# A change to a kernel

A Trainium2 kernel in raw Bass. Each change is traced through the code before it is run; then its result is given, and at the end why.

## The inputs

From the reference program:

~~~python
kernel_name = 'mk_adaln_d2_jaxref_r8_f7e1dc'
~~~

The reference program's inputs, by name, type and shape:

~~~text
L0_attn_hidden_states: float32 [2, 1024, 256]
L0_attn_in_proj_w: float32 [1024, 256]
L0_attn_conv_w: float32 [512, 4]
L0_attn_conv_b: float32 [512]
L0_attn_x_proj_w: float32 [48, 512]
L0_attn_dt_proj_w: float32 [512, 16]
L0_attn_dt_proj_b: float32 [512]
L0_attn_A_log: float32 [512, 16]
L0_attn_D: float32 [512]
L0_attn_out_proj_w: float32 [256, 512]
L0_ffn_router_w: float32 [8, 256]
L0_ffn_gate_w: float32 [8, 688, 256]
L0_ffn_up_w: float32 [8, 688, 256]
L0_ffn_down_w: float32 [8, 256, 688]
L0_c: float32 [2, 256]
L0_wmod: float32 [256, 1536]
L1_attn_Wq: float32 [3, 256, 256]
L1_attn_Wk: float32 [3, 256, 256]
L1_attn_Wv: float32 [3, 256, 256]
L1_attn_fc_w: float32 [256, 256]
L1_attn_fc_b: float32 [256]
L1_ffn_norm1_w: float32 [256]
L1_ffn_norm2_w: float32 [256]
L1_ffn_wq: float32 [256, 2048]
L1_ffn_wk: float32 [256, 512]
L1_ffn_wv: float32 [256, 512]
L1_ffn_wo: float32 [2048, 256]
L1_ffn_gate_w: float32 [256, 8]
L1_ffn_w1: float32 [8, 256, 512]
L1_ffn_w3: float32 [8, 256, 512]
L1_ffn_w2: float32 [8, 512, 256]
L1_c: float32 [2, 256]
L1_wmod: float32 [256, 1536]
~~~

## The kernel

This version passes the check below. Parts that the changes do not touch are left out, as marked.

~~~python
from contextlib import ExitStack, contextmanager
import numpy as np
import concourse.bass as bass
from concourse import mybir
P = 128
F32 = mybir.dt.float32
BF16 = mybir.dt.bfloat16
F32R = mybir.dt.float32r
I32 = mybir.dt.int32
U32 = mybir.dt.uint32
ALU = mybir.AluOpType
ACT = mybir.ActivationFunctionType
AX_X = mybir.AxisListType.X
B, L, D = 2, 1024, 256
NT = B * L // P
TB = L // P
KC = D // P
EPS = 1e-5
DI, NS, DTR, DC = 512, 16, 16, 4
CD = DI // P
EXP = 8
# ... lines 22 to 28 left out
        self.eng, self.sem, self.base, self.n = eng, sem, 0, 0
# ... lines 30 to 51 left out
def dve_rstd(dve, own, src, nrm, g, turn, rms, landed=None):
    st, mean, var, sd, rstd, t = nrm
    for j in range(NT):
        if landed is not None and j % 4 == 0:
            dve.wait_ge(landed[j // 4], 16)
# ... lines 57 to 81 left out
def over(ap, n):
    p, d = ap.shape
    return ap.rearrange("p (a d) -> p a d", a=1).to_broadcast([p, n, d])
def modvec(mod, b, which):
    return mod[:, ds(b), ds(which * D, D)].rearrange("p a d -> p (a d)")
def modulation(nc, g, c_in, wmod, c_next, wmod_next, hidden, ident_in):
    ctx = ExitStack()
    with ctx:
        sb = lambda n, s, d=F32: ctx.enter_context(nc.sbuf_tensor(f"m_{n}", s, d))
        def sem(n):
            s = ctx.enter_context(nc.semaphore(f"m_{n}"))
            g.spent.append(s)
            return s
# ... lines 95 to 97 left out
        s_c, s_w, s_io, s_silu = [sem("c0"), sem("c1")], [sem("w0"), sem("w1")], [sem("x"), sem("ident")], sem("silu")
        s_mm, s_raw, s_own, s_row, s_rowed, s_fit, s_kept = (sem(n) for n in ("mm", "raw", "own", "row", "rowed", "fit", "kept"))
        mod, ps = g.mod, g.ps
        block = ctx.enter_context(nc.Block())
        @block.sync
        def _(sp):
# ... lines 104 to 111 left out
            sp.dma_start(g.ident[:, :], ident_in).then_inc(s_io[1], 16)
# ... lines 113 to 118 left out
        def _(act):
# ... lines 120 to 123 left out
            for b in range(B):
                act.wait_ge(s_mm, b + 1)
                act.activation(mod[:, b, :], ps[:, 4 * b:4 * b + 3, :].rearrange("p a n -> p (a n)"),
                               ACT.Copy).then_inc(s_raw, 1)
            for n, bank in enumerate((3, 7, 0)):
                act.wait_ge(s_row, n + 1)
                act.activation(later[:, n * 512:(n + 1) * 512], ps[0:B, bank, :], ACT.Copy).then_inc(s_rowed, 1)
# ... lines 131 to 168 left out
def mamba(nc, g, w_in, conv_w, conv_b, xproj, dtw, dtb, a_log, dskip, w_out):
    ctx = ExitStack()
    with ctx:
        sb = lambda n, s, d=F32: ctx.enter_context(nc.sbuf_tensor(f"mb_{n}", s, d))
        x, mod, ps, ident, nrm = g.x, g.mod, g.ps, g.ident, g.nrm
        def sem(n):
            s = ctx.enter_context(nc.semaphore(f"mb_{n}"))
            g.spent.append(s)
            return s
        st, mean, var, sd, rstd, t_unused = nrm
        BK = B * CD
        NIT = BK * NS
        bb, dg = sb("bb", [P, NS, L]), sb("dg", [P, NS, L])
        ud = sb("ud", [P, 2, 2, L])
        xz, h, dbx, hts = sb("xz", [P, 2, L]), sb("h", [P, 2, L]), sb("dbx", [P, 2, L]), sb("hts", [P, 2, L])
        cw, cb, db, dsk = sb("cw", [P, CD, DC]), sb("cb", [P, CD]), sb("db", [P, CD]), sb("dsk", [P, CD])
        am = sb("am", [P, CD, NS])
        two = lambda area: area.rearrange("p a (t d) -> p (a t) d", d=D)
        xn = [two(dg[:, 0:2, :]), two(dg[:, 4:6, :])]
        hT = [dg[:, 2:4, :], bb[:, 12:14, :]]
        win = bb[:, 14:16, :]
        xa = [[bb[:, 8 + k, :] for k in range(CD)], [dg[:, 12 + k, :] for k in range(CD)]]
# ... lines 191 to 202 stand in the diff
        wout = bb[:, 7, :].rearrange("p (k n) -> p k n", k=CD)
# ... lines 204 to 210 stand in the diff
        s_dbl, s_xd = sem("dbl"), sem("xd")
        s_dt, s_low, s_exp, s_log, s_sp, s_u = sem("dt"), sem("low"), sem("exp"), sem("log"), sem("sp"), sem("u")
# ... lines 213 to 219 stand in the diff
        s_skip, s_gated, s_gin, s_op, s_res = sem("skip"), sem("gated"), sem("gin"), sem("op"), sem("res")
        block = ctx.enter_context(nc.Block())
        def pair(i):
            return flat(ps[:, 2 * i:2 * i + 2, :])
# ... lines 224 to 227 left out
        def _(sp):
            sp.dma_start(win, w_in.rearrange("(k p) n -> p k n", p=P)).then_inc(s_win, 16)
            loads = [(cw[:, :, :], conv_w.rearrange("(k p) n -> p k n", p=P)), (cb[:, :], conv_b), (db[:, :], dtb),
                     (dsk[:, :], dskip), (am[:, :, :], a_log.rearrange("(k p) n -> p k n", p=P)),
# ... lines 232 to 239 stand in the diff
            def spill_xa(b, k):
                sp.wait_ge(s_xa, b * CD + k + 1)
# ... lines 242 to 262 stand in the diff
                    sp.wait_ge(s_uout[0], 16 * (CD - 1))
                    sp.wait_ge(s_dtout[0], 16 * (CD - 1))
                else:
                    sp.wait_ge(s_dbx, (kk - 1) * NS)
                    sp.wait_ge(s_da, (kk - 1) * NS)
                if kk == CD:
                    sp.wait_ge(s_uout[1], 16 * CD)
                    sp.wait_ge(s_dtout[1], 16 * CD)
                sp.dma_start(ud[:, kk % 2, 0, :], d_u[kk]).then_inc(s_ud[kk % 2], 16)
                sp.dma_start(ud[:, kk % 2, 1, :], d_dt[kk]).then_inc(s_ud[kk % 2], 16)
            def load_xz(kk):
                if kk > 0:
                    sp.wait_ge(s_gated, kk)
                    sp.dma_start(d_g[kk - 1], xz[:, 0, :]).then_inc(s_gout, 16)
                    sp.wait_ge(s_gout, 16 * kk)
                sp.dma_start(xz[:, 0, :], d_xa[kk]).then_inc(s_xz, 16)
                sp.dma_start(xz[:, 1, :], d_z[kk]).then_inc(s_xz, 16)
            def load_rows(b, q):
                if b > 0:
                    sp.wait_ge(s_dbx, (b * CD - 1) * NS + 2 * q + 2)
                with nc.allow_non_contiguous_dma(reason="one row for all partitions"):
                    sp.dma_start(bb[:, 2 * q:2 * q + 2, :], d_b[b, 2 * q:2 * q + 2, :].rearrange(
                        "(a n) l -> a n l", a=1).to_broadcast([P, 2, L])).then_inc(s_bb[q], 16)
            def load_diag(b, q):
# ... lines 287 to 351 stand in the diff
                        load_diag(1, q - 1)
                    load_ud(kk + 1)
                    load_diag(1, NS // 2 - 1)
# ... lines 355 to 360 stand in the diff
            for b in range(B):
                for k in range(CD - b):
                    sp.dma_start(gt[b][k], d_g[b * CD + k]).then_inc(s_gin, 16)
            sp.wait_ge(s_gin, 16 * BK)
        @block.vector
        def _(dve):
# ... lines 367 to 372 left out
            def conv(i):
                k = i % CD
                dve.wait_ge(s_tap, i + 1)
                for tap in range(DC - 1):
                    late = DC - 1 - tap
                    ins = dve.scalar_tensor_tensor(xc[:, i % 2, late:L], pair(PAIR["x"][i])[:, 0:L - late], cw[:, k, tap:tap + 1],
                                                   xc[:, i % 2, late:L], ALU.mult, ALU.add)
# ... lines 380 to 383 left out
            def relu(i):
                dve.wait_ge(s_dt, i + 1)
                own(dve.tensor_scalar(dtv[i // CD][i % CD], pair(PAIR["dt"][i]), db[:, i % CD:i % CD + 1], 0.0, ALU.add, ALU.max))
                dve.scalar_tensor_tensor(low_v[i // CD][i % CD], dtv[i // CD][i % CD], -2.0, pair(PAIR["dt"][i]),
                                         ALU.mult, ALU.add).then_inc(s_low, 1)
            def steps(i):
                b, k = i // CD, i % CD
                dve.wait_ge(s_log, i + 1)
                own(dve.tensor_tensor(dtv[b][k], dtv[b][k], low_v[b][k], ALU.add))
                dve.sem_inc(s_sp, 1)
                dve.wait_ge(s_xaout[b], 16 * CD)
                dve.tensor_tensor(uv[b][k], dtv[b][k], xa[b][k], ALU.mult).then_inc(s_u, 1)
            normalised(0)
            dve.wait_ge(s_cols, 1)
            dve.tensor_copy(modT[:, :].rearrange("p (a b) -> p a b", b=1),
# ... lines 399 to 409 left out
            dve.tensor_copy(xd[1], flat(ps[0:80, 2 * PAIR["narrow"][1]:2 * PAIR["narrow"][1] + 2, :])).then_inc(s_xd, 1)
            for i in range(CD, BK):
                relu(i)
            for i in range(BK):
                steps(i)
            def skip(kk):
                dve.wait_ge(s_y, (kk + 1) * NS)
                dve.wait_ge(s_xz, 32 * (kk + 1))
                for half in range(2):
                    cut = slice(half * 512, (half + 1) * 512)
                    dve.scalar_tensor_tensor(xz[:, 0, cut], xz[:, 0, cut], dsk[:, kk % CD:kk % CD + 1], ps[:, 6 + half, :],
                                             ALU.mult, ALU.add).then_inc(s_skip, 1)
            for at in range(NIT):
# ... lines 423 to 430 stand in the diff
                if n == 1 and kk > 0:
                    skip(kk - 1)
            skip(BK - 1)
            dve.wait_ge(s_skip, 2 * BK)
            dve.tensor_tensor(xz[:, 0, :], xz[:, 0, :], xz[:, 1, :], ALU.mult).then_inc(s_gated, 1)
# ... lines 436 to 443 left out
        def _(act):
# ... lines 445 to 447 left out
            act.activation(am[:, :, :], am[:, :, :], ACT.Copy, scale=-1.0).then_inc(s_am, 1)
            act.wait_ge(s_modT, 1)
            def rows_of(b):
                for q in range(4):
                    act.wait_ge(s_tr, 4 * b + q + 1)
                    col = b * 2 * KC + q // 2
                    act.activation(hT[b][:, q // 2, (q % 2) * 512:(q % 2) * 512 + 512], ps[:, q if b == 0 else 2 + q % 2, :],
                                   ACT.Identity, bias=modT[:, col + KC:col + KC + 1], scale=modT[:, col:col + 1]).then_inc(s_hT, 1)
            def tap(i):
                k = i % CD
                act.wait_ge(s_ip, i + 1)
                if i >= 2:
                    act.wait_ge(s_xa, i - 1)
                act.activation(xc[:, i % 2, :], pair(PAIR["x"][i]), ACT.Identity, bias=cb[:, k:k + 1],
                               scale=cw[:, k, DC - 1:DC]).then_inc(s_tap, 1)
            def activated(i):
                act.wait_ge(s_conv, i + 1)
                act.activation(xa[i // CD][i % CD], xc[:, i % 2, :], ACT.Silu).then_inc(s_xa, 1)
# ... lines 466 to 469 left out
            def log1p(b):
                for i in range(b * CD, (b + 1) * CD):
                    act.wait_ge(s_exp, i + 1)
                    act.activation(low_v[b][i % CD], low_v[b][i % CD], ACT.Ln, bias=1.0).then_inc(s_log, 1)
# ... lines 474 to 483 stand in the diff
            tap(1)
            activated(0)
            tap(2)
            rows_of(1)
            activated(1)
            tap(3)
            activated(2)
            tap(4)
            activated(3)
            tap(5)
# ... lines 494 to 499 stand in the diff
            activated(6)
            activated(7)
            falling(0)
            falling(1)
# ... lines 504 to 507 left out
            for i in range(CD, BK):
                gate(i)
            act.wait_ge(s_am, 2)
            act.wait_ge(s_z, BK)
            def decay(at):
                kk, n = at // NS, at % NS
                if at == 0:
                    act.wait_ge(s_sp, 1)
# ... lines 516 to 522 left out
            for at in range(NIT):
                for half in range(2):
                    act.wait_ge(s_tp, 2 * at + half + 1)
                    if at >= 2:
                        act.wait_ge(s_y, at - 1)
                    act.activation(hts[:, at % 2, half * 512:(half + 1) * 512], ps[:, 4 + half, :], ACT.Copy).then_inc(s_ht, 1)
                if at + 2 < NIT:
# ... lines 530 to 536 stand in the diff
                    pool.wait_ge(s_u, 1)
                    pool.wait_ge(s_zout[1], 32)
                elif n == 0:
                    pool.wait_ge(s_ud[kk % 2], ud_landed(kk))
                if kk % CD == 0 and n % 2 == 0:
                    pool.wait_ge(s_bb[n // 2], 16 * (kk // CD + 1))
                if at >= 2:
                    pool.wait_ge(s_h, at - 1)
                pool.tensor_tensor(dbx[:, at % 2, :], ud[:, kk % 2, 0, :], bb[:, n, :], ALU.mult).then_inc(s_dbx, 1)
                if n == 3 and kk > 0:
                    pool.wait_ge(s_skip, 2 * kk)
# ... lines 548 to 554 stand in the diff
                            n = (b * 2 + q) * KC + k
                            tr = pe.transpose(ps[:, 6 + n // 4, (n % 4) * P:(n % 4 + 1) * P],
                                              mod[:, b, which * D + k * P:which * D + (k + 1) * P], ident[:, :])
                tr.then_inc(s_cols, 1)
            def turned(b):
                pe.wait_ge(s_xn, b + 1)
                for q in range(4):
                    if b > 0:
                        pe.wait_ge(s_hT, 4 + q - 1 if q >= 2 else 4)
                    for j in range(4):
                        tr = pe.transpose(ps[:, q if b == 0 else 2 + q % 2, j * P:(j + 1) * P],
                                          xn[b][:, 4 * (q % 2) + j, (q // 2) * P:(q // 2 + 1) * P], ident[:, :])
                    tr.then_inc(s_tr, 1)
            def product(b, c, at):
# ... lines 569 to 572 left out
                mm.then_inc(s_ip, 1)
# ... lines 574 to 590 left out
            def narrow(b, k):
# ... lines 592 to 594 left out
                if b == 1 and k == 0:
                    pe.wait_ge(s_conv, 7)
                pe.wait_ge(s_xa, b * CD + k + 1)
                for t in range(2):
                    mm = pe.matmul(ps[0:80, 2 * PAIR["narrow"][b] + t, :], wx[:, k, :], xa[b][k][:, t * 512:(t + 1) * 512],
# ... lines 600 to 608 stand in the diff
                    pe.wait_ge(s_conv, 8)
                elif i in (2, 3):
                    pe.wait_ge(s_low, i - 1)
                elif i in (5, 6):
                    pe.wait_ge(s_low, i - 2)
                for t in range(2):
# ... lines 615 to 621 stand in the diff
            inner(2)
            turned(1)
            inner(3)
            inner(4)
            narrow(0, 0)
            narrow(0, 1)
# ... lines 628 to 633 stand in the diff
            steps(1)
            narrow(1, 0)
            narrow(1, 1)
            steps(2)
            narrow(1, 2)
            steps(3)
            narrow(1, 3)
            for i in range(CD, BK):
                steps(i)
            for i in range(BK):
                gated(i)
            pe.wait_ge(s_z, BK)
            def turn_state(at):
                pe.wait_ge(s_h, at + 1)
                for half in range(2):
                    if at >= 1:
                        pe.wait_ge(s_ht, 2 * (at - 1) + half + 1)
                    for q in range(4):
                        c = (4 * half + q) * P
                        tr = pe.transpose(ps[:, 4 + half, q * P:(q + 1) * P], h[:, at % 2, c:c + P], ident[:, :])
# ... lines 654 to 661 stand in the diff
                        pe.wait_ge(s_skip, 2 * kk - 1 + half)
                    for q in range(4):
                        c = (4 * half + q) * P
                        mm = pe.matmul(ps[:, 6 + half, q * P:(q + 1) * P], hts[:, at % 2, c:c + P], dg[:, n, c:c + P],
                                       start=(n == 0 and q == 0), stop=(n == NS - 1), skip_group_check=True)
# ... lines 667 to 672 left out
            pe.wait_ge(s_gin, 16 * BK)
            pe.wait_ge(s_gated, BK)
# ... lines 675 to 684 left out
        self.ap, self.at = ap, 0
# ... lines 686 to 698 left out
def spread(ap, n):
    p, d = ap.shape
    return ap.rearrange("p (d a) -> p d a", a=1).to_broadcast([p, d, n])
MOE_SEMS = ("in", "acc", "rows", "pad", "own", "nrm", "xn", "wt", "cols", "modT", "res", "tr", "xT", "lg", "lgT",
# ... lines 703 to 706 left out
def moe(nc, g, layer, F, router, gate_w, up_w, down_w, hs=None, norm_w=None, out=None, ahead=()):
    ctx = ExitStack()
    with ctx:
        sb = lambda n, s, d=F32: ctx.enter_context(nc.sbuf_tensor(f"e{layer}_{n}", s, d))
        sem = lambda n: g.moe_sems[n]
        x, mod, ps, ident = g.x, g.mod, g.ps, g.ident
# ... lines 713 to 718 left out
        S = SLOT_TILES
        W = D + EXP
        RING = 4
        NG = NT // 4
        ROWS = B * L
# ... lines 724 to 763 left out
        modT = sb("modT", [P, 4 * KC]) if hs is None else None
# ... lines 765 to 771 left out
        s_cols, s_modT, s_res = sem("cols"), sem("modT"), sem("res")
        s_tr, s_xT, s_lg, s_lgT, s_bt = sem("tr"), sem("xT"), sem("lg"), sem("lgT"), sem("bt")
# ... lines 774 to 782 left out
        def _(sp):
# ... lines 784 to 814 left out
            for dst, src, landed in ahead:
                sp.dma_start(dst, src).then_inc(landed, 16)
# ... lines 817 to 841 left out
        def _(act):
# ... lines 843 to 846 left out
            for r in range(NG):
                act.wait_ge(s_tr, r + 1)
# ... lines 849 to 852 left out
                for k in range(KC):
                    if hs is None:
                        q = (r // (NG // B)) * 2 * KC + k
                        ins = act.activation(xTg[:, r % 2, k, :], ps[:, 2 * (r % 2) + k, :], ACT.Identity,
                                             bias=modT[:, q + KC:q + KC + 1], scale=modT[:, q:q + 1])
                    else:
                        ins = act.activation(xTg[:, r % 2, k, :], ps[:, 2 * (r % 2) + k, :], ACT.Copy)
                ins.then_inc(s_xT, 1)
                if r >= 1:
# ... lines 862 to 864 left out
                    act.activation(lgT[:, (r - 1) % 2, :], ps[0:EXP, 4 + (r - 1) % 2, :], ACT.Copy).then_inc(s_lgT, 1)
            act.wait_ge(s_lg, NG)
            act.wait_ge(s_bt, NG - 2)
            act.activation(lgT[:, (NG - 1) % 2, :], ps[0:EXP, 4 + (NG - 1) % 2, :], ACT.Copy).then_inc(s_lgT, 1)
# ... lines 869 to 873 left out
            act.activation(v[:, 0, :, :], oht[:, :, :], ACT.Copy, scale=p1).then_inc(s_v0, 1)
            for i in range(S):
# ... lines 876 to 882 left out
                for a in range(2):
                    n = HALF if a == 0 else NF - HALF
                    ins = act.activation(hT[:, i % 2, a * HALF * P:(a * HALF + n) * P], ps[:, 4 + a, 0:n * P], ACT.Copy)
                ins.then_inc(s_hts, 1)
        @block.tensor
        def _(pe):
            if hs is None:
                for b in range(B):
                    for q, which in enumerate((CB, SB)):
                        for k in range(KC):
                            n = (b * 2 + q) * KC + k
                            tr = pe.transpose(ps[:, 6 + n // 4, (n % 4) * P:(n % 4 + 1) * P],
                                              mod[:, b, which * D + k * P:which * D + (k + 1) * P], ident[:, :])
                tr.then_inc(s_cols, 1)
            pe.wait_ge(s_in, 16 * NIN)
            def turn(r):
# ... lines 899 to 901 left out
                for k in range(KC):
                    for t in range(4):
                        tr = pe.transpose(ps[:, 2 * (r % 2) + k, t * P:(t + 1) * P],
                                          xn[:, 4 * r + t, k * P:(k + 1) * P], ident[:, :])
                tr.then_inc(s_tr, 1)
# ... lines 907 to 913 left out
            def back(r):
# ... lines 915 to 917 left out
                for t in range(4):
                    tr = pe.transpose(ps[:, 6, (4 * r + t) * EXP:(4 * r + t + 1) * EXP], lgT[:, r % 2, t * P:(t + 1) * P],
                                      ident[0:EXP, 0:EXP])
                tr.then_inc(s_bt, 1)
# ... lines 922 to 941 left out
            def turn_x(i):
# ... lines 943 to 945 left out
                for k in range(KC):
                    tr = pe.transpose(ps[:, 7, k * P:(k + 1) * P], xin[:, i % RING, k * P:(k + 1) * P], ident[:, :])
                tr.then_inc(s_xtp, 1)
# ... lines 949 to 961 left out
            def turn_h(i):
# ... lines 963 to 965 left out
                for c, (f0, n) in enumerate(FCH):
                    a, col = (0, c) if c < HALF else (1, c - HALF)
                    tr = pe.transpose(ps[0:n, 4 + a, col * P:(col + 1) * P], hh[:, f0:f0 + n], ident[:, :])
                tr.then_inc(s_thp, 1)
# ... lines 970 to 990 left out
        def _(dve):
            own = Own(dve, s_own)
            st, mean, var, sd, rstd, t = nrm
            if hs is None:
                dve_rstd(dve, own, x, nrm, g, 1, False)
                for j in range(NT):
# ... lines 997 to 999 left out
                    if j == 3:
                        dve.wait_ge(s_cols, 1)
                        dve.tensor_copy(modT[:, :].rearrange("p (a b) -> p a b", b=1),
                                        ps[:, 6:8, :].rearrange("p a (q c) -> p (a q) c", c=P)[:, :, 0:1]).then_inc(s_modT, 1)
            else:
                norm = Norm(dve, own, g, hs)
                norm.spread(1, True)
# ... lines 1007 to 1018 left out
            if hs is None:
                for b in range(B):
                    h = xn[:, b * TB:(b + 1) * TB, 0:D]
                    dve.wait_ge(s_tr, (b + 1) * NG // B)
                    own(dve.tensor_tensor(h, h, over(mod[:, b, CB * D:(CB + 1) * D], TB), ALU.mult))
                    ins = dve.tensor_tensor(h, h, over(mod[:, b, SB * D:(SB + 1) * D], TB), ALU.add)
                ins.then_inc(s_xn, 1)
            if hs is not None:
                for r in range(NG // B, NG):
                    four = slice(4 * r, 4 * r + 4)
                    own(dve.tensor_tensor(res[:, four, :], hs[:, four, :],
                                          over(mod[:, r // (NG // B), GB * D:(GB + 1) * D], 4), ALU.mult))
# ... lines 1031 to 1036 left out
            for k in range(2):
                own(dve.tensor_reduce(top[:, k, :], byj(lg), AX_X, ALU.max))
                own(dve.tensor_tensor(tk, lg, over(top[:, k, :], EXP), ALU.is_equal))
                own(dve.tensor_tensor(tk, tk, spread(e8, NT), ALU.mult))
                own(dve.tensor_reduce(den[:, :], byj(tk), AX_X, ALU.max))
                own(dve.tensor_tensor(hot[:, k, :, :], spread(e8, NT), over(den[:, :], EXP), ALU.is_equal))
# ... lines 1043 to 1050 left out
            for k in range(2):
                own.mark(dve.tensor_tensor(wsum[:, k, :, :], hot[:, k, :, :], over(prob[:, k, :], EXP), ALU.mult))
# ... lines 1053 to 1059 left out
            own(dve.tensor_tensor(cmp, incl[:, :, NT - 1:NT].to_broadcast([P, EXP, NT]), over(row16, EXP), ALU.is_gt))
# ... lines 1061 to 1063 left out
            own(dve.scalar_tensor_tensor(slot, spread(first8[:, :], NT), float(P), posr, ALU.mult, ALU.add))
# ... lines 1065 to 1077 left out
            dve.tensor_tensor(oht[:, :, :], over(row40, 2 * NT), spread(tilef[:, :], S), ALU.is_equal).then_inc(s_oht, 1)
# ... lines 1079 to 1139 left out
class Norm:
# ... lines 1141 to 1145 left out
    def spread(self, b, rms):
        dve, own = self.dve, self.own
        st, mean, var, sd, rstd, t = self.g.nrm
        c = slice(b * TB, (b + 1) * TB)
        own.wait()
        own(dve.tensor_tensor(mean[:, c], st[:, c, 1], st[:, c, 4], ALU.add))
        own(dve.tensor_tensor(t[:, c], st[:, c, 1], st[:, c, 4], ALU.subtract))
        own(dve.scalar_tensor_tensor(t[:, c], t[:, c], 0.25, t[:, c], ALU.mult, ALU.mult))
        own(dve.tensor_tensor(var[:, c], st[:, c, 2], st[:, c, 5], ALU.add))
        own(dve.scalar_tensor_tensor(var[:, c], var[:, c], 1.0 / D, t[:, c], ALU.mult, ALU.add))
        own(dve.tensor_scalar(mean[:, c], mean[:, c], 0.5, None, ALU.mult))
        if rms:
            own(dve.tensor_tensor(t[:, c], mean[:, c], mean[:, c], ALU.mult))
            own(dve.tensor_tensor(var[:, c], var[:, c], t[:, c], ALU.add))
        dve.tensor_scalar(var[:, c], var[:, c], EPS, None, ALU.add).then_inc(self.g.s_var, 1)
# ... lines 1161 to 1174 left out
    def modulated(self, dst, j0, n, which, op):
        self.own.wait()
        h = dst[:, j0:j0 + n, :]
        ins = self.dve.tensor_tensor(h, h, over(self.g.mod[:, j0 // TB, which * D:(which + 1) * D], n), op)
        self.own(ins)
# ... lines 1180 to 1192 left out
class Ahead:
    AHEAD = 4
    def __init__(self, ctx, nc, g, hs):
        sb = lambda n, s, d=F32: ctx.enter_context(nc.sbuf_tensor(f"h_{n}", s, d))
        sem = lambda n: ctx.enter_context(nc.semaphore(f"h_{n}"))
# ... lines 1198 to 1204 left out
        at, part = 0, {}
# ... lines 1206 to 1229 left out
def attn1(nc, g, pre, fc_w, fc_b, norm_w, wq, wk, wv):
    ctx = ExitStack()
    with ctx:
        sb = lambda n, s, d=F32: ctx.enter_context(nc.sbuf_tensor(f"a1_{n}", s, d))
        sem = lambda n: ctx.enter_context(nc.semaphore(f"a1_{n}"))
        x, mod, ps, ident, hs = g.x, g.mod, g.ps, g.ident, pre.hs
# ... lines 1236 to 1248 left out
        RING = LAG + 1
# ... lines 1250 to 1321 left out
        def _(pe):
# ... lines 1323 to 1348 left out
            for t in todo:
# ... lines 1350 to 1354 left out
                if what == "flip":
                    for c in range(TB):
                        if i == 0 and c % 4 == 0:
                            pe.wait_ge(s_xn, 2 * b + c // 4 + 1)
                        tr = pe.transpose(ps[:, o + c // 4, (c % 4) * P:(c % 4 + 1) * P], rows_of(b % 2 if b < B else 1)[:, c, i * P:(i + 1) * P], ident[:, :])
                    tr.then_inc(s_unit, 1)
# ... lines 1361 to 1416 left out
        def _(act):
            def product(n):
# ... lines 1419 to 1421 left out
                act.activation(flat(wf[:, n % 4, :, :]), ps[:, product_bank(n), :], ACT.Copy, scale=1.0 if n % 2 == 0 else 1.0 / AH).then_inc(s_wf, 1)
                act.wait_ge(s_wf, n + 1)
                act.activation(wm[HI][:, n, :, :], wf[:, n % 4, :, :], ACT.Copy).then_inc(s_wh, 1)
# ... lines 1425 to 1429 left out
            def head_high(c):
                at = (slice(None), slice(None), slice(*PIECES[c]))
                act.wait_ge(s_next, 16 * 7)
                act.activation(pre.wh[HI][at], pre.w_s[at], ACT.Copy).then_inc(s_nh, 1)
            roots = {(0, 0, 3): (1, 2), (1, 0, 5): (0, 3), (1, 1, 3): (0, 4)}
            ropes = []
            def rope_high(i):
                act.wait_ge(s_turned, i + 1)
                act.activation(roped(i, HI), turned[0], ACT.Copy).then_inc(s_rh, 1)
            for t in todo:
                what, b, h, i = t
                if what == "flip":
                    act.wait_ge(s_unit, number[t] + 1)
                    act.activation(hT_of(b)[HI][:, i, :], pair(number[t]), ACT.Copy).then_inc(s_hi, 1)
                elif what == "key":
                    act.wait_ge(s_unit, number[t] + 1)
                    act.activation(kT[HI][(b * AH + h) % 2][:, i, :], pair(number[t]), ACT.Copy).then_inc(s_hi, 1)
                elif what == "val":
# ... lines 1448 to 1450 left out
                    act.activation(flat(v[:, 4 * i:4 * i + 4, :]), pair(number[t]), ACT.Copy).then_inc(s_v, 1)
                elif what == "score":
# ... lines 1453 to 1463 left out
                    act.activation(eh[HI][:, r % RING, :], e[:, r % 2, :], ACT.Copy).then_inc(s_eh, 1)
# ... lines 1465 to 1472 left out
                elif what == "evict":
                    act.wait_ge(s_av, AH * TB)
                    for q in range(TB // 2):
                        act.activation(flat(hs[:, 2 * q:2 * q + 2, :]), ps[:, 4 + q, :], ACT.Copy).then_inc(s_acc, 1)
# ... lines 1477 to 1479 left out
        def _(dve):
# ... lines 1481 to 1518 left out
            def small():
                dve.tensor_copy(pre.mask[:, :], pre.mask_f)
                dve.tensor_copy(pre.ident_b[:, :], ident[:, :]).then_inc(s_bf, 1)
# ... lines 1522 to 1578 left out
        def _(pool):
# ... lines 1580 to 1586 left out
            for t in todo:
# ... lines 1588 to 1592 left out
                elif what == "score":
# ... lines 1594 to 1598 left out
                    if (b, h, i) in ((0, 0, 4), (0, 2, 3)):
# ... lines 1600 to 1602 left out
                        pool.tensor_tensor(x[:, half, :], x[:, half, :], over(gafb, TB), ALU.add).then_inc(s_fold, 1)
# ... lines 1604 to 1612 left out
def attn2(nc, g, pre, wq, wk, wv, wo):
    ctx = ExitStack()
    with ctx:
        sb = lambda n, s, d=F32: ctx.enter_context(nc.sbuf_tensor(f"a2_{n}", s, d))
        sem = lambda n: ctx.enter_context(nc.semaphore(f"a2_{n}"))
        x, mod, ps, ident = g.x, g.mod, g.ps, g.ident
# ... lines 1619 to 1709 left out
        home, earlier, holds, at = {}, {}, {}, 0
# ... lines 1711 to 1751 left out
        def _(dve):
# ... lines 1753 to 1778 left out
            def chores(u):
                c = []
                if u == 0:
# ... lines 1782 to 1788 left out
                    c += [lambda: norm.spread(1, True), lambda: None, lambda: (norm.inverse(1, 2), dve.sem_inc(s["spare"], 1))]
# ... lines 1790 to 1892 left out
        def _(act):
            def high_weights(u, c):
# ... lines 1895 to 1897 left out
                act.activation(wh[HI][at], w_s[at], ACT.Copy).then_inc(s["whigh"], 1)
# ... lines 1899 to 1910 left out
            def high(u, i):
                a, _ = rotated(u)
                act.wait_ge(s["sum"], u * NPROJ + i + 1 - AHEAD)
                act.activation(kT[HI] if i == KEY else qT[HI][i - 1], a[:, i % 2, :], ACT.Copy).then_inc(s["high"], 1)
            for q in range(TB // 2):
                act.activation(flat(summed[:, 2 * q:2 * q + 2, :]), ps[:, 4 + q, :], ACT.Copy).then_inc(s["acc"], 1)
            turns = 0
            held, unhigh = [], []
            for n, (what, u, i, h) in enumerate(todo):
                if what == "turn":
                    k = turned[u, i, h]
                    act.wait_ge(s["tp"], k + 1)
                    act.activation(eT[:, k % ER, :], ps[:, bank[what, u, i, h], :], ACT.Copy).then_inc(s["eT"], 1)
# ... lines 1924 to 1934 left out
                elif what == "flip":
                    act.wait_ge(s["tr"], i + 1)
                    act.activation(hT[HI][:, i, :], pair(unit[what, u, i, h]), ACT.Copy).then_inc(s["hT"], 1)
                elif what == "values":
                    act.wait_ge(s["unit"], done[what, u, i, h])
                    act.activation(v[:, 4 * i:4 * i + 4, :, :].rearrange("p c a d -> p (c a d)"), pair(unit[what, u, i, h]), ACT.Copy).then_inc(s["v"], 1)
                elif what == "value" and h == i:
# ... lines 1942 to 1944 left out
                    act.activation(ao[:, rows[u, i] % 2, :, :].rearrange("p a b -> p (a b)"), ps[:, 6 + rows[u, i] % 2, :], ACT.Copy).then_inc(s["ao"], 1)
# ... lines 1946 to 1953 left out
        def _(pe):
# ... lines 1955 to 1972 left out
            for token in todo:
# ... lines 1974 to 1977 left out
                if what == "flip":
                    if i == 0:
                        pe.wait_ge(s["xn"], 1)
                    for c in range(TB):
                        tr = pe.transpose(ps[:, o + c // 4, (c % 4) * P:(c % 4 + 1) * P],
                                          x[:, c, i * P:(i + 1) * P], ident[:, :])
                    tr.then_inc(s["tr"], 1)
# ... lines 1985 to 2022 left out
                elif what == "turn":
# ... lines 2024 to 2029 left out
                    for h in range(REP):
                        tr = pe.transpose(ps[:, bank[token], h * P:(h + 1) * P], probs(i, h, j * P, (j + 1) * P), ident[:, :])
                    tr.then_inc(s["tp"], 1)
# ... lines 2033 to 2055 left out
def program(nc, d, out):
    g = Shared()
    ctx = ExitStack()
    with ctx:
        g.x = ctx.enter_context(nc.sbuf_tensor("x", [P, NT, D], F32))
        g.mod = ctx.enter_context(nc.sbuf_tensor("mod", [P, B, 6 * D], F32))
        g.ident = ctx.enter_context(nc.sbuf_tensor("ident", [P, P], F32))
        g.ps = ctx.enter_context(nc.psum_tensor("ps", [P, 8, 512], F32))
# ... lines 2064 to 2069 left out
        g.nrm = norm_buffers(lambda n, s: ctx.enter_context(nc.sbuf_tensor(n, s, F32)), "n")
# ... lines 2071 to 2077 left out
        with hsctx:
            hs = hsctx.enter_context(nc.sbuf_tensor("hs", [P, NT, D], F32))
# ... lines 2080 to 2134 left out
~~~

## The check

Each version is built for the chip and then run in the instruction-level simulator with its race detector on. The run must end, and the outputs must be finite and agree with the reference within bounds. A version can fail by a data race, a semaphore race, a deadlock, NaN or inf, wrong values, a read of memory that it has not written, or a refusal by the build. The simulator fills memory that was never written with NaN and refuses most reads of bytes that still belong to an earlier tile.

## Change 1, to the kernel above

~~~diff
--- before.py
+++ after.py
@@ -191,12 +191,12 @@
         dtv = [[ud[:, 0, 1, :]] + [bb[:, 4 + k, :] for k in range(1, CD)], [dg[:, 8 + k, :] for k in range(CD)]]
         uv = [[ud[:, 0, 0, :]] + xa[0][1:], xa[1]]
         low_v = [[bb[:, k, :] for k in range(CD)], [dg[:, 4 + k, :] for k in range(CD)]]
-        zeros = dbx[:, 0, :]
-        zr = [xz[:, 0, :], xz[:, 1, :], dbx[:, 0, :], dbx[:, 1, :], h[:, 0, :], h[:, 1, :], xz[:, 0, :], xz[:, 1, :]]
+        stage = [dbx[:, 0, :], dbx[:, 1, :], xz[:, 0, :], xz[:, 1, :]]
+        zr = [xz[:, 0, :], xz[:, 1, :], dbx[:, 0, :], dbx[:, 1, :], xz[:, 0, :], xz[:, 1, :], bb[:, 10, :], bb[:, 11, :]]
         words = ud[:, 1, :, :].rearrange("p b l -> p (b l)")
         wx = words[:, 0:CD * 80].rearrange("p (k n) -> p k n", k=CD)
         wdt = words[0:DTR, 512:512 + DI]
-        modT = sb("modT", [P, 4 * KC])
+        modT, ct = sb("modT", [P, 4 * KC]), sb("ct", [P, TB * NS])
         xc = h[:, :, :]
         xd = [hts[0:80, 0, :], hts[0:80, 1, :]]
         gt = [[bb[:, k, :] for k in range(CD)], [bb[:, 4 + k, :] for k in range(CD - 1)] + [xz[:, 0, :]]]
@@ -204,7 +204,7 @@
         tmp = h[:, 0, 0:2 * D].rearrange("p (a d) -> p a d", a=2)
         dram = lambda n, s: nc.dram_tensor(f"mb_{n}", s, F32, kind="Internal").ap()
         d_u, d_dt, d_xa, d_z, d_g = (dram(n, [BK, P, L]) for n in ("du", "ddt", "dxa", "dz", "dgat"))
-        d_b, d_c, d_dg = dram("db_rows", [B, NS, L]), dram("dc_rows", [B, NS, L]), dram("ddiag", [NS, P, L])
+        d_b, d_c, d_dg = dram("db_rows", [B, NS, L]), dram("dc_rows", [NS, L]), dram("ddiag", [NS, P, L])
         s_in, s_win, s_own, s_am = sem("in"), sem("win"), sem("own"), sem("am")
         s_cols, s_modT, s_xn, s_tr, s_hT, s_ip = sem("cols"), sem("modT"), sem("xn"), sem("tr"), sem("hT"), sem("ip")
         s_tap, s_conv, s_xa, s_z = sem("tap"), sem("conv"), sem("xa"), sem("z")
@@ -213,7 +213,8 @@
         s_zout, s_uout = [sem(f"zout{n}") for n in range(CD)], [sem("uout0"), sem("uout1")]
         s_xaout, s_dtout, s_bout = [sem("xaout0"), sem("xaout1")], [sem("dtout0"), sem("dtout1")], sem("bout")
         s_cout = sem("cout")
-        s_zero, s_zfill, s_dgout = sem("zero"), sem("zfill"), sem("dgout")
+        s_ctp, s_ct, s_dg, s_dgout = sem("ctp"), sem("ct"), sem("dg"), sem("dgout")
+        s_dgfull = [sem(f"dgfull{n}") for n in range(4)]
         s_ud, s_xz, s_gout = [sem("ud0"), sem("ud1")], sem("xz"), sem("gout")
         s_bb, s_dgin = [sem(f"bb{q}") for q in range(NS // 2)], [sem(f"dgin{q}") for q in range(NS // 2)]
         s_da, s_dbx, s_h, s_tp, s_ht, s_y = sem("da"), sem("dbx"), sem("h"), sem("tp"), sem("ht"), sem("y")
@@ -232,8 +233,6 @@
                      (wx, xproj.rearrange("(k p) n -> p k n", p=P)), (wdt, dtw)]
             for dst, src in loads:
                 sp.dma_start(dst, src).then_inc(s_in, 16)
-            sp.wait_ge(s_zero, 1)
-            sp.dma_start(d_dg.rearrange("n p l -> p n l"), over(zeros, NS)).then_inc(s_zfill, 16)
             def spill_z(i):
                 sp.wait_ge(s_z, i + 1)
                 sp.dma_start(d_z[i], zr[i]).then_inc(s_zout[i // 2], 16)
@@ -242,21 +241,17 @@
                 sp.dma_start(d_xa[b * CD + k], xa[b][k]).then_inc(s_xaout[b], 16)
             def spill_rows(b):
                 sp.wait_ge(s_xd, b + 1)
-                sp.dma_start(d_c[b], xd[b][32:48, :]).then_inc(s_cout, 16)
+                if b == 1:
+                    sp.dma_start(d_c, xd[b][32:48, :]).then_inc(s_cout, 16)
                 sp.dma_start(d_b[b], xd[b][64:80, :]).then_inc(s_bout, 16)
-            def spill_steps(b, k):
-                sp.wait_ge(s_sp, b * CD + k + 1)
-                sp.dma_start(d_dt[b * CD + k], dtv[b][k]).then_inc(s_dtout[b], 16)
-                sp.wait_ge(s_u, b * CD + k + 1)
-                sp.dma_start(d_u[b * CD + k], uv[b][k]).then_inc(s_uout[b], 16)
-            def place_words(b):
+            def spill_diag(j):
+                sp.wait_ge(s_dg, j + 1)
+                sp.dma_start(d_dg[(j + 2) % NS], stage[j % 4] if j < NS - 2 else dg[:, j + 2 - NS, :]).then_inc(s_dgfull[j % 4], 16)
+            def place_words(q):
                 flat_dg = d_dg.rearrange("n p l -> n (p l)")
-                sp.wait_ge(s_zfill, 16)
-                sp.wait_ge(s_cout, 16 * (b + 1))
                 with nc.allow_non_contiguous_dma(reason="only the diagonals"):
-                    for q in range(TB):
-                        sp.dma_start(flat_dg[:, q * P:q * P + (P - 1) * (L + 1) + 1:L + 1],
-                                     d_c[b, :, q * P:(q + 1) * P]).then_inc(s_dgout, 16)
+                    sp.dma_start(flat_dg[:, q * P:q * P + (P - 1) * (L + 1) + 1:L + 1],
+                                 d_c[:, q * P:(q + 1) * P]).then_inc(s_dgout, 16)
             def load_ud(kk):
                 if kk == 1:
                     sp.wait_ge(s_low, BK)
@@ -287,65 +282,80 @@
                 if b > 0:
                     sp.wait_ge(s_y, (b * CD - 1) * NS + 2 * q + 2)
                 sp.dma_start(dg[:, 2 * q:2 * q + 2, :], d_dg[2 * q:2 * q + 2].rearrange("n p l -> p n l")).then_inc(s_dgin[q], 16)
+            def spill_dt(b, k):
+                sp.wait_ge(s_sp, b * CD + k + 1)
+                sp.dma_start(d_dt[b * CD + k], dtv[b][k]).then_inc(s_dtout[b], 16)
+            def spill_u(b, k):
+                sp.wait_ge(s_u, b * CD + k + 1)
+                sp.dma_start(d_u[b * CD + k], uv[b][k]).then_inc(s_uout[b], 16)
             for k in range(CD):
                 spill_xa(0, k)
             spill_xa(1, 0)
             spill_rows(0)
             spill_xa(1, 1)
-            place_words(0)
-            spill_xa(1, 2)
-            spill_xa(1, 3)
-            sp.wait_ge(s_tr, 4)
-            sp.wait_ge(s_dgout, 16 * TB)
-            load_diag(0, 0)
-            spill_rows(1)
-            for k in range(1, CD):
-                spill_steps(0, k)
-                spill_z(k - 1)
-            spill_z(CD - 1)
-            sp.wait_ge(s_u, CD)
+            for j in range(NS):
+                spill_diag(j)
+                if j in (4, 7):
+                    spill_xa(1, 2 + (j == 7))
+                if j == 12:
+                    spill_rows(1)
             sp.wait_ge(s_bout, 16 * B)
+            sp.wait_ge(s_sp, 2)
             load_rows(0, 0)
+            spill_dt(0, 1)
+            spill_u(0, 1)
+            spill_z(0)
+            spill_z(1)
+            spill_dt(0, 2)
+            spill_z(2)
+            spill_u(0, 2)
+            sp.wait_ge(s_sp, CD)
             load_rows(0, 1)
+            spill_dt(0, 3)
+            spill_u(0, 3)
+            spill_z(3)
             sp.wait_ge(s_ip, BK + CD)
+            for landed in s_dgfull:
+                sp.wait_ge(landed, 16 * NS // 4)
             load_diag(0, 1)
             sp.wait_ge(s_dtout[0], 16 * (CD - 1))
             load_rows(0, 2)
             load_rows(0, 3)
+            sp.wait_ge(s_sp, CD + 2)
+            load_diag(0, 2)
             sp.wait_ge(s_xaout[0], 16 * CD)
             sp.wait_ge(s_uout[0], 16 * (CD - 1))
             load_rows(0, 4)
-            load_rows(0, 5)
+            sp.wait_ge(s_sp, BK)
+            load_diag(0, 3)
             for k in range(CD):
-                spill_steps(1, k)
-                if k < 2:
-                    spill_z(CD + k)
-            sp.wait_ge(s_log, BK)
-            sp.wait_ge(s_sp, BK)
-            load_diag(0, 2)
-            load_diag(0, 3)
+                spill_dt(1, k)
             spill_z(6)
             spill_z(7)
             sp.wait_ge(s_dtout[1], 16 * CD)
+            sp.wait_ge(s_u, BK)
             load_diag(0, 4)
+            sp.wait_ge(s_zout[3], 32)
+            load_rows(0, 5)
             load_diag(0, 5)
+            for k in range(CD):
+                spill_u(1, k)
+            sp.wait_ge(s_ip, 2 * BK)
+            load_rows(0, 6)
             sp.wait_ge(s_xaout[1], 16 * CD)
             sp.wait_ge(s_uout[1], 16 * CD)
             load_diag(0, 6)
+            load_rows(0, 7)
             load_diag(0, 7)
-            sp.wait_ge(s_ip, 2 * BK)
-            load_rows(0, 6)
-            load_rows(0, 7)
+            spill_z(4)
+            spill_z(5)
             load_ud(1)
             for landed in s_zout:
                 sp.wait_ge(landed, 32)
             load_xz(0)
-            for q in range(NS // 2):
-                sp.wait_ge(s_dgin[q], 16)
-            place_words(1)
             for kk in range(1, BK):
                 if kk == CD:
-                    sp.wait_ge(s_dgout, 32 * TB)
+                    sp.wait_ge(s_dgout, 16 * TB)
                     load_rows(1, 0)
                     for q in range(1, NS // 2):
                         load_rows(1, q)
@@ -355,6 +365,13 @@
                 elif kk + 1 < BK:
                     load_ud(kk + 1)
                 load_xz(kk)
+                if kk in (1, 2):
+                    if kk == 1:
+                        sp.wait_ge(s_cout, 16)
+                        for q in range(1, NS // 2):
+                            sp.wait_ge(s_dgin[q], 16)
+                    for q in range((kk - 1) * TB // 2, kk * TB // 2):
+                        place_words(q)
             last = (BK - 1) * NS
             sp.wait_ge(s_dbx, last + 8)
             sp.dma_start(wout, w_out.rearrange("(k p) n -> p k n", p=P)).then_inc(s_gin, 16)
@@ -423,8 +440,6 @@
                 kk, n = at // NS, at % NS
                 dve.wait_ge(s_da, at + 1)
                 dve.wait_ge(s_dbx, at + 1)
-                if at == 0:
-                    dve.wait_ge(s_zout[2], 32)
                 if at >= 2:
                     dve.wait_ge(s_tp, 2 * (at - 1))
                 dve.tensor_tensor_scan(h[:, at % 2, :], pair(at % 2), dbx[:, at % 2, :], 0.0, ALU.mult, ALU.add).then_inc(s_h, 1)
@@ -474,10 +489,13 @@
             def gate(i):
                 act.wait_ge(s_ip, BK + i + 1)
                 if i == 0:
-                    act.wait_ge(s_zfill, 16)
-                    act.wait_ge(s_xa, BK)
+                    for landed in s_dgfull:
+                        act.wait_ge(landed, 16 * NS // 4)
+                if i == CD:
+                    act.wait_ge(s_zout[0], 32)
                 if i == 6:
-                    act.wait_ge(s_zout[0], 32)
+                    act.wait_ge(s_xaout[0], 16 * CD)
+                    act.wait_ge(s_uout[0], 16 * (CD - 1))
                 act.activation(zr[i], pair(PAIR["z"][i]), ACT.Silu).then_inc(s_z, 1)
             rows_of(0)
             tap(0)
@@ -494,6 +512,8 @@
             activated(4)
             act.wait_ge(s_dbl, 1)
             act.activation(xd[0], flat(ps[0:80, 2 * PAIR["narrow"][0]:2 * PAIR["narrow"][0] + 2, :]), ACT.Copy).then_inc(s_xd, 1)
+            act.wait_ge(s_ctp, 1)
+            act.activation(ct[:, :], ps[:, 2, 0:TB * NS], ACT.Copy).then_inc(s_ct, 1)
             tap(6)
             activated(5)
             tap(7)
@@ -530,7 +550,15 @@
                     decay(at + 2)
         @block.gpsimd
         def _(pool):
-            pool.memset(zeros, 0.0).then_inc(s_zero, 1)
+            pool.wait_ge(s_ct, 1)
+            for j in range(NS):
+                n = (j + 2) % NS
+                if 4 <= j < NS - 2:
+                    pool.wait_ge(s_dgfull[j % 4], 16 * (j // 4))
+                if j == NS - 2:
+                    pool.wait_ge(s_tr, 4)
+                pool.tensor_tensor((stage[j % 4] if j < NS - 2 else dg[:, n, :]).rearrange("p (q c) -> p q c", q=TB), over(ident[:, :], TB),
+                                   spread(ct[:, n::NS], P), ALU.mult).then_inc(s_dg, 1)
             for at in range(NIT):
                 kk, n = at // NS, at % NS
                 if at == 0:
@@ -548,7 +576,7 @@
                     pool.tensor_tensor(xz[:, 0, :], xz[:, 0, :], xz[:, 1, :], ALU.mult).then_inc(s_gated, 1)
         @block.tensor
         def _(pe):
-            def columns():
+            def modulated():
                 for b in range(B):
                     for q, which in enumerate((CA, SA)):
                         for k in range(KC):
@@ -600,9 +628,16 @@
                                    start=(k == 0), stop=(k == CD - 1))
                 if k == CD - 1:
                     mm.then_inc(s_dbl, 1)
+            def columns():
+                pe.wait_ge(s_xd, 1)
+                for q in range(TB):
+                    tr = pe.transpose(ps[:, 2, q * NS:(q + 1) * NS], xd[0][32:48, q * P:(q + 1) * P], ident[32:48, 32:48])
+                tr.then_inc(s_ctp, 1)
             def steps(i):
                 b, k = i // CD, i % CD
                 pe.wait_ge(s_xd, b + 1)
+                if i == 0:
+                    pe.wait_ge(s_ct, 1)
                 if i == 1:
                     pe.wait_ge(s_conv, 6)
                 elif i == CD:
@@ -615,7 +650,7 @@
                     mm = pe.matmul(ps[:, 2 * PAIR["dt"][i] + t, :], wdt[:, k * P:(k + 1) * P],
                                    xd[b][0:DTR, t * 512:(t + 1) * 512], start=True, stop=True)
                 mm.then_inc(s_dt, 1)
-            columns()
+            modulated()
             turned(0)
             inner(0)
             inner(1)
@@ -628,6 +663,7 @@
             inner(5)
             narrow(0, 2)
             narrow(0, 3)
+            columns()
             inner(6)
             steps(0)
             inner(7)
@@ -654,8 +690,10 @@
                     tr.then_inc(s_tp, 1)
             def sum_state(at):
                 kk, n = at // NS, at % NS
-                if kk % CD == 0 and n % 2 == 0:
-                    pe.wait_ge(s_dgin[n // 2], 16 * (kk // CD + 1))
+                if kk == 0 and n == 0:
+                    pe.wait_ge(s_dg, NS)
+                elif kk % CD == 0 and n % 2 == 0:
+                    pe.wait_ge(s_dgin[n // 2], 16 * (kk // CD + 1) if n > 0 else 16)
                 for half in range(2):
                     pe.wait_ge(s_ht, 2 * at + half + 1)
                     if n == 0 and kk > 0:
~~~

### Trace

1. Hunks, in order.
- `zeros` goes. `stage` = dbx0, dbx1, xz0, xz1. `zr[4..5]` move from h to xz, `zr[6..7]` to bb10, bb11. `ct` [P,128] is added.
- `d_c` shrinks to [NS, L].
- s_zero and s_zfill go; s_ctp, s_ct, s_dg and s_dgfull[4] arrive.
- SP: the zero fill goes, `spill_diag` is new, `place_words(q)` serves batch 1 only, and the spill/load order is rebuilt.
- DVE: the s_zout[2] wait at `at == 0` goes.
- ACT: new gate waits and a copy of bank 2 into `ct`.
- Pool: 16 products replace the memset.
- PE: the old `columns` becomes `modulated`; the new `columns` transposes into bank 2; `steps(0)` waits s_ct; `sum_state` waits change.

2. Is the new transpose legal and correct? The input is `xd[0][32:48, q*P:(q+1)*P]`, 16 partitions by 128, with `ident[32:48, 32:48]`. Both start at partition 32, an allowed row position, and that identity block is 16x16. The output is [128,16] at columns 16q to 16q+15, so q=0..7 fills columns 0..127, all that ACT copies. `pe.wait_ge(s_xd, 1)` covers the producer. Then `ct[p, 16q+n]` = C[n, 128q+p].

3. Do the products give the same diagonals? `ct[:, n::NS]` has 8 elements for every n. `spread` makes [P,8,128] and `over(ident, TB)` the same shape. Element (p, 128q+c) is ident[p,c]*C[n,128q+p], nonzero only at c=p. The old flat address 128q + p*(L+1) is row p, column 128q+p: the same place. Off-diagonals are written as zero, replacing the fill. GpSimd touches only SBUF here.

4. Bank 2: can another engine still hold it? PAIR is left out, so exact pairs cannot be set down. `turned(1)` uses banks 2 and 3; ACT's `rows_of(1)` precedes the xd[0] copy that raises s_xd, and `columns` waits on that. Following use: `steps(0)` waits s_ct, which fits dt[0] living in pair 1. The four pairs also fit: x[5] (steps(1) waits s_conv 6), x[6] (narrow(1) waits s_conv 7), x[7] (steps(4) waits s_conv 8), and dt[0], which before needed only s_xd 1. So inner(6) and inner(7) appear to be elsewhere. Nothing printed contradicts this.

5. Stage rotation. Pool j=0..3 writes dbx0, dbx1, xz0, xz1 without a slot wait. j=4 waits s_dgfull[0]>=16, from spill 0; j=9 waits s_dgfull[1]>=32, from spills 1 and 5; j=13 waits s_dgfull[1]>=48, from spills 1, 5 and 9. Each stage's next spill waits for s_dg of the product that waited for its predecessor, so no two DMAs can mix in those partial counts. j=14 and 15 go to dg0, dg1 after s_tr>=4, when `turned(0)` has finished reading xn[0]. Spill 14 writes d_dg[0] from dg0, spill 15 d_dg[1] from dg1. Every s_dgfull ends at 64, matching `16 * NS // 4`.

6. Could the SP loop jam? At j=4 it needs s_xa 7, at j=7 s_xa 8, at j=12 s_xd 2. ACT's new s_ctp wait needs only narrow(0) and s_xd 1. Activated(6) and (7) stand before any gate. DVE's xd[1] copy needs relu(0..3), whose PE steps wait s_low 1 and 2. None needs s_dgfull. gate(0) then waits for all 16 spills, which can finish. The ordering of lines 504 to 507 is left out, but gates 0..3 wait on no later SP spill.

7. The z spills. gate(4) overwrites xz0 after s_zout[0]>=32, hence spills 0 and 1. SP issues these before any wait for gate(4). gate(6) writes bb10, formerly xa[0][2]/uv[0][2]; it waits s_xaout[0] 64 and s_uout[0] 48, so both DMA readers and DVE's products are over. narrow(0) finished before ACT's s_dbl wait. spill_z(6), (7) need no spill of 4 or 5. `load_rows(0, 5)`, which fills bb10 and bb11, follows s_zout[3]>=32. Spills 4 and 5 precede the all-s_zout wait before `load_xz(0)`. Pool waits s_zout[1] before dbx. The removed DVE wait guarded h slots that no z tile uses now.

8. The early loads, one by one.
- rows 0 fills bb0,1 = low_v[0][0,1]: s_sp 2, raised after those adds.
- rows 1: s_sp 4. rows 2,3 fill bb4..7: dtout[0] 48 plus spill_u(0,3)'s s_u 4, so the multiply readers are done.
- diag 1 fills hT[0]: s_ip 12.
- diag 2 fills low_v[1][0,1]: s_sp 6. diag 3: s_sp 8.
- diag 4,5 fill dtv[1]: dtout[1] 64 and s_u 8.
- rows 6,7 fill hT[1] and win: s_ip 16.
- diag 6,7 fill xa[1]: xaout[1] and uout[1] at 64; s_xd 2 was met earlier, closing narrow(1).
s_log for steps 4..7 comes from ACT before the printed gates 4..7, so s_sp 8 does not need a later spill.

9. Is the s_cout wait too late for hts1? The d_c DMA reads xd[1] = hts1, and ACT overwrites hts1 at at=1, while s_cout is waited only at kk=1. The d_b DMA follows on the same SP queue, also 16 partitions, therefore on the same 16 engines. The Trainium skill's DMA page says that when a later descriptor completes, an earlier one in that queue has finished reading. `sp.wait_ge(s_bout, 16 * B)` leads to s_bb, dbx, h, tp and the ht write, so the read is ordered.

10. Batch 1 words. At kk=1 SP waits s_cout 16 and s_dgin[1..7] 16, so the batch-0 loads have read d_dg; diag 0 was never loaded and its fill has landed. q=0..3 go then, q=4..7 at kk=2: 8 increments make s_dgout 128, the value waited at kk=4. s_dgin[0] gets its first 16 only from batch 1; `sum_state` at kk=4, n=0 asks 16, and at n=2 asks 32 of s_dgin[1]. At kk=0, n=0 `pe.wait_ge(s_dg, NS)` covers dg0, dg1.

11. Space: in bytes, bb, dg, ud and the four pairs are 180224, x 16384, mod 12288, ident 512, ct 512, the small tensors 432, nrm near 704: 211056 against about 212,800. Other program allocations are left out, so the total cannot be formed; growth is 512 bytes. Semaphores grow by five; that total is also unseen.

12. Weighing: no printed line gives a fault. The riskiest new access is PE's write of bank 2, closed by `pe.wait_ge(s_xd, 1)` before it and `pe.wait_ge(s_ct, 1)` after it, subject to the unseen PAIR. The hts1 read stands second, closed by the s_bout wait. The forecast is that the version passes; the remaining doubt is a bank race or space.

Verdict before the run: it passes the check (chance of passing: 82 in 100).

### Result

The version passed the check. It also gave the right result on a Trainium2 chip.

## Why change 1 passed

A near version failed with a data race:

~~~text
RaceCondition: Single-core race (core 0)
WRITE(mb_dg) without proper synchronization with prior op READ(mb_dg) which is DVE instruction #114, but this WRITE is only synchronized with DVE instructions through #113. The current op is SDMA packets on HWDGE queue of SP (qSPDynamicHW) engines 0,1,2,3,4,5,6,7,8,9,10,11,12,13,14,15 (#74 on engine 0).
Prior Instruction I-614 : DVE TensorTensor wait:S[mb_xaout1]>=64 out=[dt.float32@mb_dg_set+15360:[[16384, 128], [1, 1024]]] in=[dt.float32@mb_dg_set+11264:[[16384, 128], [1, 1024]], dt.float32@mb_dg_set+15360:[[16384, 128], [1, 1024]]] op=AluOpType.mult  update:S[mb_u]++1
[cut]
~~~

From that version to this one:

~~~diff
--- before.py
+++ after.py
@@ -334,4 +334,5 @@
             spill_z(7)
             sp.wait_ge(s_dtout[1], 16 * CD)
+            sp.wait_ge(s_u, BK)
             load_diag(0, 4)
             sp.wait_ge(s_zout[3], 32)
~~~

The added line guards `load_diag(0, 4)` and `load_diag(0, 5)`. They fill dg 8 to 11, which held `dtv[1]`. In `steps`, DVE adds, raises s_sp, then multiplies: the multiply reads `dtv[b][k]` again after s_sp. So `sp.wait_ge(s_dtout[1], 16 * CD)` proves the adds and the DMA copies, but not the last multiply. `sp.wait_ge(s_u, BK)` proves all eight multiplies.

The near version lacked exactly that line. Its message names I-614, a TensorTensor multiply reading offsets 11264 and 15360. Divided by 1024 these are dg 11, `dtv[1][3]`, and dg 15, `xa[1][3]`: the last multiply, i = 7, with update S[mb_u]. The writing DMA was ordered only through DVE #113. Its destination is not printed; likely it is `load_diag(0, 5)`, which fills dg 10 and 11.

In the kernel before the change, `spill_steps(1, k)` waited for s_u before these loads. The new order moves `spill_u(1, k)` after them, so a separate wait is needed. The rule, a DMA's write must wait for the last compute read of its bytes, comes from the message; which op is last comes from the code.

The trace in hindsight. The forecast was right. Step 8 decided it: "diag 4,5 fill dtv[1]: dtout[1] 64 and s_u 8" names the wait that the near version lacks. Step 12 ranked bank 2 as riskiest instead; no run tests that ranking.
Step 11 is false in "the small tensors 432": 64 + 3 x 16 + 256 + 32 = 400, so its sum becomes 211024.
Step 4 on PAIR, step 6 on the gates and the xd[1] copy, and step 8 on s_log before gates 4 to 7 rest on left-out lines. Step 8 also skips `load_rows(0, 4)`, kept by the s_xaout[0] and s_uout[0] waits. The pass settles the doubt on bank 2 for the simulator, and the one on space, since the version built; the right chip result is reported too.

To carry over. When spills are split and loads into reused SBUF move ahead of some of them, check for each load that a wait covers the last compute read of those bytes, not only the DMA that copied them out.
